# A change to a kernel

A Trainium2 kernel in raw Bass. Each change is traced through the code before it is run; then its result is given, and at the end why.

## The inputs

The reference program's inputs, by name, type and shape:

~~~text
x: float32 [4, 512, 256]
ctx_1024: float32 [4, 512, 256]
L0_attn_W_in: float32 [1024, 256]
L0_attn_conv_w: float32 [512, 4]
L0_attn_conv_b: float32 [512]
L0_attn_W_xproj: float32 [33, 512]
L0_attn_A_log: float32 [16]
L0_attn_D_param: float32 [512]
L0_attn_W_out: float32 [256, 512]
L0_xattn_ig_kernel: float32 [768, 4]
L0_xattn_ig_bias: float32 [4]
L0_xattn_fg_kernel: float32 [768, 4]
L0_xattn_fg_bias: float32 [4]
L0_xattn_outnorm_weight: float32 [4, 64]
L0_ffn_gate_w: float32 [256, 8]
L0_ffn_w1: float32 [8, 256, 1024]
L0_ffn_w2: float32 [8, 1024, 256]
L0_ffn_w3: float32 [8, 256, 1024]
~~~

## The kernel

This version passes the check below. Parts that the changes do not touch are left out, as marked.

~~~python
from contextlib import ExitStack
import concourse.bass as bass
from concourse import mybir
F32 = mybir.dt.float32
F32R = mybir.dt.float32r
BF16 = mybir.dt.bfloat16
I32 = mybir.dt.int32
ALU = mybir.AluOpType
ACT = mybir.ActivationFunctionType
AX_X = mybir.AxisListType.X
RMAX = bass.bass_isa.ReduceOp.max
P = 128
B, S, D = 4, 512, 256
T = B * S
NQ = S // P
NT = T // P
# ... lines 17 to 19 left out
NS, NSP = 16, 32
TAPS = 4
NX = 2 * NS + 1
CH = 32
NC = P // CH
H = 4
# ... lines 26 to 29 left out
NB = 48
REGION = T + P
ROW = D + 4
WCOLS = 2 * KD * F + (F // P) * D
SURE = 2 * T // P // 2
# ... lines 35 to 45 left out
ENDS = ((0, 2), (2, 4), (6, 4), (10, 4), (14, 2))
# ... lines 47 to 55 left out
def decoder_kernel(nc, x, xT, ctx, ctxT, w_inT, conv_w, conv_b, w_xT, a_log, d_param, w_outT, gate_k, gate_b,
                   outnorm, router_w, w_exp, out):
    slots = nc.dram_tensor("slots", [(E * REGION) + P, ROW], F32).ap()
    total = nc.dram_tensor("total", [T + P, D], F32).ap()
    yscan = nc.dram_tensor("scan_out", [P, B, NJ, S], F32).ap()
    coef = nc.dram_tensor("scan_coef", [S, 3 * B * NS], F32).ap()
    with ExitStack() as stack:
        def sb(name, cols, dt=F32):
            return stack.enter_context(nc.sbuf_tensor(name, [P, cols], dt))
        def sem(name):
            return stack.enter_context(nc.semaphore(name))
# ... lines 67 to 69 left out
        with ExitStack() as early:
            region1, region2, region3, region4 = (
                early.enter_context(nc.sbuf_tensor(f"region{k + 1}", [P, n], F32))[:, :] for k, n in enumerate((n1, n2, n3, n4)))
        with nc.sbuf_tensor("under_wstage", [P, n1 + n2 + n3], F32), nc.sbuf_tensor("wstage", [P, WCOLS], F32) as raw:
            wstage = raw[:, :]
        region1r = sb("experts_x", n1, F32R)
        bigr = sb("experts_w", n2 + n3 + n4, F32R)
        region3r = bigr[:, n2:n2 + n3]
        def carve(region, at, shape):
            n = 1
            for s in shape:
                n *= s
            v = region[:, at[0]:at[0] + n]
            at[0] += n
            names = "abcdef"[:len(shape)]
            if len(shape) == 1:
                return v
            return v.rearrange(f"p ({' '.join(names)}) -> p {' '.join(names)}",
                               **{c: s for c, s in zip(names[1:], shape[1:])})
        at = [0]
        winT = carve(region1, at, (KD, 2 * DI))
        cbuf = carve(region1, at, (CBUFS, S))
        at = [0]
# ... lines 93 to 98 left out
        at = [0]
# ... lines 100 to 114 left out
        at = [0]
        vaug = carve(region2, at, (NT, H, DV))
        ctxc = carve(region2, at, (KD, T))
        at = [0]
        xc = carve(region3, at, (NJ, T))
        at = [0]
# ... lines 121 to 129 left out
        at = [0]
# ... lines 131 to 143 left out
        def wslot(off):
            return bigr[:, bass.ds(off, 2 * WCOLS)]
        at = [0]
        xg = carve(region1, at, (2, ROW))
# ... lines 148 to 151 left out
        endTh = carve(region1r, at, (2, 4, P))
        endTl = carve(region1r, at, (2, 4, P))
        assert at[0] <= KD * 2 * DI + 4 * 516 + 2 * S
        at = [late]
        hTh = carve(region3r, at, (2, 4, P))
        hTl = carve(region3r, at, (2, 4, P))
        assert at[0] <= NJ * T, at
        ya = region2[:, 0:NT * D].rearrange("p (i d) -> p i d", d=D)
        woutT = sb("woutT", NJ * D)[:, :].rearrange("p (j d) -> p j d", j=NJ)
        convw = sb("convw", NJ * TAPS)[:, :].rearrange("p (j k) -> p j k", j=NJ)
        convb = sb("convb", NJ)
        dpar = sb("dpar", NJ)
        alog = sb("alog", NS)
        gk = sb("gk", 3 * KD * 2 * H)[:, :].rearrange("p (k g) -> p k g", k=3 * KD)
        gb = sb("gb", 2 * H)
# ... lines 167 to 173 left out
        since = sb("since", (NC - 1) * P)
# ... lines 175 to 180 left out
        mask_la = sb("mask_la", NC - 1)
        mask_ra = sb("mask_ra", NC - 1)
        eid = sb("eid", E)
        eoff = sb("eoff", E)
        tokid = sb("tokid", NT)
# ... lines 186 to 192 stand in the diff
        horner = carve(small, at, (NT,))
        xmax = carve(small, at, (NT,))
# ... lines 195 to 204 stand in the diff
        lfpre = carve(small, at, (B, NQ, H))
        av = carve(small, at, (NT, H))
        cumS = carve(small, at, (NT, H))
        emx = carve(small, at, (NT, H))
# ... lines 209 to 217 stand in the diff
        mrest = decay.rearrange("p a h t -> p (a h t)")[:, 0:S]
        mpart = prob.rearrange("p a h t -> p (a h t)")[:, 0:S // 2].bitcast(BF16)
        apad = carve(region1, at, (NT, NSP))
        hbuf = carve(region1, at, (NQ, H, DH))
        mS = carve(region1, [at[0] - NQ * D], (NQ, B, NSP))
        mrow = carve(region1, [at[0] - NQ * D + NQ * B * NSP], (S,))
        assert NQ * D >= NQ * B * NSP + S
        x2c = carve(region1, at, (NQ, KD, P))
        cmp16 = carve(region1, at, (E, NT))
        cmpb = carve(region1, at, (NB + 2, E))
        spare = [late + 2 * 2 * HALF]
        cmps = carve(region3, spare, (NB + 3, E))
        cmpe = carve(region3, spare, (NB, E))
# ... lines 231 to 238 left out
        at, flat = [0], xcol.rearrange("p k t -> p (k t)")
        hgrp = carve(flat, at, (2, NC, 2 * 4, CH))
        hmid = carve(flat, at, (2, NC, 2 * 4, CH))
        hend = hmid[:, 0].rearrange("p a c r -> p (a c r)").rearrange("p (u n) -> p u n", u=2)
        assert at[0] <= KD * T
        at = [0]
# ... lines 245 to 266 left out
        tab_n = sb("tab_n", 4, I32)
# ... lines 268 to 271 left out
        meta = sb("meta", 2 * 6)[:, :].rearrange("p (s c) -> p s c", s=2)
        kept = sb("kept", 2 * 2)[:, :].rearrange("p (s c) -> p s c", s=2)
# ... lines 274 to 279 left out
        bank = [stack.enter_context(nc.psum_tensor(f"bank{k}", [P, 512], F32)) for k in range(8)]
# ... lines 281 to 363 left out
        filled = [sem(f"bank{k}_filled") for k in range(8)]
        drained = [sem(f"bank{k}_drained") for k in range(8)]
        ld_taps, ld_conv, ld_x, ld_small, ld_ctx = (sem(f"{n}_loaded") for n in ("taps", "conv", "x", "small", "ctx"))
        ld_win, ld_xT = [sem(f"win{n}_loaded") for n in range(4)], [sem(f"xT{b}_loaded") for b in range(B)]
        consts_done = sem("consts_done")
        pool_step, dve_step, act_step = sem("pool_step"), sem("dve_step"), sem("act_step")
        tap_done, conv_done, xc_done = sem("tap_done"), sem("conv_done"), sem("xc_done")
        zs_done = sem("zs_done")
        vmin_done, exp_done, dtA_done = sem("vmin_done"), sem("exp_done"), sem("dtA_done")
        aneg_done = sem("aneg_done")
        bbar_done, cumexp_done = sem("bbar_done"), sem("cumexp_done")
        la_done, ra_done, factors_done, guard_in = (sem(n) for n in ("la_done", "ra_done", "factors_done", "guard_in_done"))
        guard_done, guard_red, bad_done, scan_checked = (sem(n) for n in ("guard_done", "guard_reduced", "bad_done", "scan_checked"))
        hst_done, y_ready, gated = sem("hst_done"), sem("y_ready"), sem("gated")
        x1_done, gk_done, mneg_done = sem("x1_done"), sem("gk_done"), sem("mneg_done")
        gabs_done, gexp_done, lf_done, a_done, mrow_done, z_done, args_done, fac_done = (sem(n) for n in (
            "gabs_done", "gln_done", "lf_done", "a_done", "mrow_done", "zsel_done", "args_done", "fac_done"))
        vones_done, kw_done, kw_first = sem("vones_done"), sem("kw_done"), sem("kw_first_done")
        prob_done, heads_done, resid_done, x2_done = (sem(n) for n in ("prob_done", "heads_done", "resid_done", "x2_done"))
        var_done, rs_done = sem("var_done"), sem("rs_done")
        scale2_done = sem("norm2_scale_done")
        picks_done, rexp_in, rexp_done, row_done, scattered, last_scattered = (sem(n) for n in (
            "picks_done", "router_exp_in", "router_exp_done", "row_done", "scattered", "last_scattered"))
        tables_done, events_done = sem("tables_done"), sem("events_done")
        fb_dma, fb_step, fb_gate, fb_out = (sem(f"fallback_{n}") for n in ("dma", "step", "gate", "out"))
        w_loaded, w_hi, w_ready, w_again, w_step = (sem(n) for n in ("w_loaded", "w_hi", "w_ready", "w_again", "w_step"))
        w_lo, w_part, w_rest, pool_gate, act_gate, sp_gate = (sem(n) for n in (
# ... lines 391 to 397 stand in the diff
             "xg_turned", "xgh_done", "xgT_done", "meta_step", "meta_done", "up_done", "silu_done", "mid_done", "h_turned",
             "hTh_done", "hTl_done", "down_done", "rid_done", "yout_done"))
        y_sent = [sem(f"y{s}_sent") for s in range(2)]
        total_set = sem("total_set")
        slots_cleared, first_loaded, first_silu, first_high = (sem(n) for n in (
            "slots_cleared", "first_loaded", "first_silu_done", "first_high_done"))
        y_back = [sem(f"yback{n}_loaded") for n in range(len(ENDS))]
        shift_done, fin_done, out_done = sem("shift_done"), sem("fin_done"), sem("out_done")
        def wait_filled(eng, item):
            k, n = place[item]
            eng.wait_ge(filled[k], n + 1)
        def wait_drained(eng, item):
            k, n = place[item]
            eng.wait_ge(drained[k], n + 1)
        def drain(item, ins):
            ins.then_inc(drained[place[item][0]], 1)
        def ps(item):
# ... lines 415 to 429 stand in the diff
            w_in, xk = w_inT.rearrange("(k p) m -> p k m", p=P), xT.rearrange("(k p) t -> p k t", p=P)
            def input_of(b):
                part = slice(b * S, (b + 1) * S)
                sp.dma_start(xcol[:, :, part], xk[:, :, part]).then_inc(ld_xT[b], 16)
            def weights_of(n, first, last):
                sp.dma_start(winT[:, :, first:last], w_in[:, :, first:last]).then_inc(ld_win[n], 16)
# ... lines 436 to 454 left out
            sp.dma_start(total[T:T + P, :], padrow[:, 0:D]).then_inc(total_set, 16)
# ... lines 456 to 469 left out
            def residual(u):
                first, n = UNITS[u]
                sp.wait_ge(x2_done, u + 1)
                sp.dma_start(total[first * P:(first + n) * P, :].rearrange("(i p) d -> p i d", p=P),
                             xtok[:, first:first + n, 0:D]).then_inc(total_set, 16)
            sp.dma_start(wstage, w_exp[0]).then_inc(w_loaded, 16)
            for u in range(2):
                residual(u)
            sp.wait_ge(w_ready, 1)
            sp.dma_start(wstage, w_exp[1]).then_inc(w_loaded, 16)
            for u in range(2, len(UNITS)):
                residual(u)
            sp.wait_ge(scattered, 16 * 2 * EARLY)
            sp.dma_start(fxg, slots[0:P, :]).then_inc(first_loaded, 16)
# ... lines 484 to 490 stand in the diff
            sp.wait_ge(events_done, 1)
            events = sp.value_load(tab_n[0:1, 2:3], min_val=2, max_val=E)
            def regroup(g, s):
                if not isinstance(g, int) or g >= 2:
                    sp.wait_ge(turned, 2 * g - 2)
                    sp.sem_inc(sp_gate, 1)
                sp.wait_ge(mid_done, 2 * g + 2)
                for c in range(NC):
                    sp.dma_start(hgrp[CH * c:CH * (c + 1), s].rearrange("p a q r -> p (a q r)"),
                                 hmid[:, s, c].rearrange("p q r -> p (q r)")).then_inc(grouped[s], 16)
            def expert_of(n):
                return sp.value_load(tab_ev[0:1, bass.ds(n, 1)], min_val=0, max_val=E - 1)
            def load_up(e, half):
                part = slice(half * UP_PART, (half + 1) * UP_PART)
                sp.dma_start(wstage[:, part], w_exp[bass.ds(e, 1)].squeeze(0)[:, part]).then_inc(w_up_loaded, 16)
            def load_down(e):
                sp.dma_start(wstage[:, ACT_PART:], w_exp[bass.ds(e, 1)].squeeze(0)[:, ACT_PART:]).then_inc(w_down_loaded, 16)
            def event_of(g):
                return sp.value_load(tab_event[0:1, bass.ds(g, 1)], min_val=1, max_val=E - 1)
            def load_ahead(g):
                begun = sp.value_load(tab_load[0:1, bass.ds(g, 1)], min_val=0, max_val=7)
                far = not isinstance(g, int) or g > 3
                with sp.If(begun > 0):
                    for n in range(2 if far else 1):
                        with sp.If((begun & (1 << n)) > 0):
                            event = event_of(g - (n + 1))
                            e = expert_of(event + 2)
                            sp.wait_ge(w_low_up, 2 * event + n)
                            load_up(e, n)
                    if far:
                        with sp.If((begun & 4) > 0):
                            event = event_of(g - 3)
                            e = expert_of(event + 2)
                            sp.wait_ge(w_ready, event + 2)
                            load_down(e)
            sp.wait_ge(y_sent[1], 16)
            regroup(0, 0)
            regroup(1, 1)
            with sp.If(events > 2):
                sp.wait_ge(w_ready, 2)
# ... lines 531 to 534 left out
            with sp.If(events > 2):
                load_down(expert_of(2))
            load_ahead(2)
            def pair(p):
                regroup(2 * p - 1, 1)
# ... lines 540 to 550 stand in the diff
            for u, (first, n) in enumerate(ENDS):
                sp.dma_start(ya[:, first:first + n, :], rows_of(total, u)).then_inc(y_back[u], 16)
            for u, (first, n) in enumerate(ENDS):
# ... lines 554 to 559 stand in the diff
                n[0] += 1
                ins.then_inc(fb_step, 1)
                pool.wait_ge(fb_step, n[0])
            dst = coef.rearrange("(q p) (w b n) -> w b p q n", p=P, w=3, b=B)
            for w, src in enumerate((abar[:, :, 0:NS], bbar, xdbl[:, :, NS:2 * NS])):
# ... lines 565 to 579 left out
            with pool.Fori(0, S // per) as it:
                pool.dma_start(fb_c, coef.rearrange("(c s) w -> c (s w)", s=per)[bass.ds(it, 1), :]
                               .squeeze(0).partition_broadcast(P)).then_inc(fb_dma, 16)
                pool.wait_ge(fb_dma, 16 * 3 * B + 16 * (it + 1))
                for s in range(per):
# ... lines 585 to 595 left out
                    pool.sem_inc(fb_gate, 1)
# ... lines 597 to 602 left out
                pool.sem_inc(fb_gate, 1)
                pool.dma_start(yscan.rearrange("p b j t -> p (b j) t")[:, :, bass.ds(it * per, per)],
                               fb_y.rearrange("p b j t -> p (b j) t")).then_inc(fb_out, 16)
                pool.wait_ge(fb_out, 16 * (it + 1))
# ... lines 607 to 609 left out
        def _(pool):
            count = [0]
            def link(ins):
                count[0] += 1
                ins.then_inc(pool_step, 1)
                pool.wait_ge(pool_step, count[0])
# ... lines 616 to 668 left out
            asked = [0]
            def rsqrt(n, at=0):
                asked[0] += 1
                pool.wait_ge(var_done, asked[0])
                pool.tensor_tensor(rsy[:, at:at + n], rsv[:, at:at + n], neghalf.to_broadcast([P, n]), ALU.pow).then_inc(rs_done, 1)
# ... lines 674 to 688 left out
            def head_weights(u):
                pool.wait_ge(heads_done, u + 1)
                first, n = UNITS[u]
                rows = hbuf[:, first % NQ:first % NQ + n].rearrange("p q h d -> p q (h d)")
# ... lines 693 to 738 left out
            pool.indirect_dma_start(out=total, out_offset=bass.IndirectOffsetOnAxis(ap=frid[:, 0:1], axis=0),
                                    in_=fyout, in_offset=None, compute_op=ALU.add).then_inc(y_sent[1], 16)
# ... lines 741 to 748 left out
            with pool.If(e > 1):
                pool.dma_start(wstage, w_exp[bass.ds(e, 1)].squeeze(0)).then_inc(w_again, 16)
                pool.wait_ge(w_again, 16)
                pool.tensor_tensor(hi_of(slot_at[1]), wstage, bc(zero[:, 0], 1, [P, WCOLS]), ALU.add).then_inc(w_step, 1)
                pool.wait_ge(w_step, 1)
                pool.tensor_tensor(lo_of(slot_at[1]), wstage, hi_of(slot_at[1]).bitcast(F32), ALU.subtract).then_inc(w_step, 1)
                pool.wait_ge(w_step, 2)
            pool.sem_inc(w_low_up, 1)
            pool.sem_inc(w_ready, 1)
            def event_of(g):
                return pool.value_load(tab_event[0:1, bass.ds(g, 1)], min_val=1, max_val=E - 1)
            def next_off(g):
                return pool.value_load(tab_noff[0:1, bass.ds(g, 1)], min_val=0, max_val=max(slot_at))
            def low_up(g):
                event, off = event_of(g), next_off(g)
                pool.wait_ge(w_hi, event + 2)
                pool.sem_inc(pool_gate, 1)
# ... lines 766 to 769 left out
            def split_down(g):
                event, off = event_of(g), next_off(g)
                pool.wait_ge(w_low_up, 2 * event + 1)
                pool.wait_ge(w_down_loaded, 16 * event)
                pool.wait_ge(down_done, 2 * g)
                pool.sem_inc(pool_gate, 1)
                pool.tensor_tensor(hi_of(off)[:, ACT_PART:], wstage[:, ACT_PART:], bc(zero[:, 0], 1, [P, WCOLS - ACT_PART]),
                                   ALU.add).then_inc(w_rest, 1)
                pool.wait_ge(w_rest, event)
                pool.sem_inc(pool_gate, 1)
                pool.tensor_tensor(lo_of(off)[:, ACT_PART:], wstage[:, ACT_PART:], hi_of(off).bitcast(F32)[:, ACT_PART:],
                                   ALU.subtract).then_inc(w_ready, 1)
            def send_block(g, s):
                pool.wait_ge(y_sent[1 - s], 8 * (g + s) if s else 8 * g + 16)
                pool.wait_ge(yout_done, g + 1)
                pool.sem_inc(pool_gate, 1)
                pool.indirect_dma_start(out=total, out_offset=bass.IndirectOffsetOnAxis(ap=rid[:, s:s + 1], axis=0),
                                        in_=yout[:, s], in_offset=None, compute_op=ALU.add).then_inc(y_sent[s], 16)
            def begins(g):
                return pool.value_load(tab_first[0:1, bass.ds(g, 1)], min_val=0, max_val=1) > 0
            def pair(p):
                for s in range(2):
# ... lines 792 to 794 left out
                    if not isinstance(g, int) or g >= 2:
                        send_block(g - 2, s)
                        with pool.If(begins(g - 1)):
                            split_down(g - 1)
                    with pool.If(begins(g)):
# ... lines 800 to 811 stand in the diff
                j = n % NJ
                wait_filled(act, ("xp", n))
                if n == 0:
                    act.wait_ge(ld_taps, 16 * 2)
                if n >= CBUFS:
                    act.wait_ge(xc_done, n - CBUFS + 1)
                act.activation(cbuf[:, n % CBUFS], ps(("xp", n))[:, :], ACT.Identity, bias=convb[:, j:j + 1],
                               scale=convw[:, j, TAPS - 1:TAPS]).then_inc(tap_done, 1)
# ... lines 820 to 827 left out
            def input_sums(b):
# ... lines 829 to 831 left out
                drain(("xdT", b), act.copy(xdT, ps(("xdT", b))[:, :]))
            def by_tokens(b):
                for q in range(NQ):
                    i = NQ * b + q
                    wait_filled(act, ("xt", i))
                    drain(("xt", i), act.copy(xct(b, q), ps(("xt", i))[:, :]))
# ... lines 838 to 854 left out
            act.activation(expv, horner, ACT.Exp).then_inc(exp_done, 1)
# ... lines 856 to 896 left out
            rows = slice(0, (B - 1) * NSP)
# ... lines 898 to 923 left out
                    ins = act.copy(hs[r, b % 2, :, :, par, :], ps(("H", b))[r, 0:(NQ - 1) * 2 * DV].rearrange(
                        "p (c h d) -> p c h d", c=NQ - 1, h=2))
                drain(("H", b), ins)
            def decays(i):
# ... lines 928 to 930 left out
                for h in range(H):
                    ins = act.activation(decay[:, i % 2, h, :], ps(("nm", i))[:, h * P:(h + 1) * P], ACT.Exp,
                                         bias=av[:, i, h:h + 1])
# ... lines 934 to 945 left out
            def weigh_keys(b, some):
# ... lines 947 to 952 left out
                for n in some:
                    s, c = pairs[n]
                    for h in range(H):
                        ins = act.activation(kw[:, n, h, :], vaug[:, NQ * b + s, h, 0:DH], ACT.Identity,
                                             scale=fac[:, NQ - 1 + n, b, h:h + 1])
                if n == len(pairs) - 1:
                    ins.then_inc(kw_done, 1)
            def norm2_apply(u):
                first, n = UNITS[u]
                act.wait_ge(scale2_done, u + 1)
                for i in range(first, first + n):
                    row = xtok[:, i, 0:D]
# ... lines 965 to 993 left out
            for u in range(2):
                wait_filled(act, ("fhT", u))
                act.copy(fhTh[:, u], ps(("fhT", u))[:, :].rearrange("p (c t) -> p c t", t=P)).then_inc(first_high, 1)
            wait_filled(act, ("num", NT - 1))
            act.wait_ge(w_loaded, 32)
            act.copy(hi_of(slot_at[1]), wstage).then_inc(w_hi, 1)
            def slot_of(g):
                return act.value_load(tab_slot[0:1, bass.ds(g, 1)], min_val=0, max_val=E * REGION)
            def load_rows(g, s):
                slot = slot_of(g)
                act.wait_ge(xg_turned, g - 1)
                act.sem_inc(act_gate, 1)
                act.wait_ge(meta_done, g - 1)
                act.dma_start(xg[:, s], slots[bass.ds(slot, P), :]).then_inc(xg_loaded[s], 16)
            def silu(g, u):
                act.wait_ge(up_done, 2 * g + (u + 1))
                act.activation(gsil[:, u], bank[2 * u][:, :], ACT.Silu).then_inc(sil_done, 1)
            def high_turned(g, u):
                act.wait_ge(turned, 2 * g + (u + 1))
# ... lines 1013 to 1018 stand in the diff
                    off = act.value_load(tab_noff[0:1, bass.ds(g, 1)], min_val=0, max_val=max(slot_at))
                    act.wait_ge(up_done, 2 * g)
                    act.wait_ge(w_up_loaded, 32 * event)
                    act.sem_inc(act_gate, 1)
                    act.copy(hi_of(off)[:, 0:ACT_PART], wstage[:, 0:ACT_PART]).then_inc(w_hi, 1)
            def pair(p):
                for s in range(2):
                    g = 2 * p + s
                    silu(g, 0)
                    if isinstance(g, int) and g == 0:
                        silu(g, 1)
# ... lines 1030 to 1035 left out
                        continue
                    load_rows(g + 2, s)
                    silu(g, 1)
                    for u in range(2):
                        high_turned(g - 1, u)
# ... lines 1041 to 1061 stand in the diff
            def link(ins):
                count[0] += 1
                ins.then_inc(dve_step, 1)
                dve.wait_ge(dve_step, count[0])
# ... lines 1066 to 1068 left out
            def convolve(n):
# ... lines 1070 to 1079 left out
                dve.sem_inc(drained[place[("xp", n)][0]], 1)
# ... lines 1081 to 1119 left out
            dve.sem_inc(drained[place["cumB"][0]], 1)
# ... lines 1121 to 1143 left out
                    ins = dve.tensor_copy(hst[:, 0], ps(("S", 0))[:, :])
                else:
                    ins = dve.scalar_tensor_tensor(hst[:, q], hst[:, q - 1], dec[:, q:q + 1], ps(("S", q))[:, :],
                                                   ALU.mult, ALU.add)
# ... lines 1148 to 1171 left out
            asked = [0]
# ... lines 1173 to 1181 left out
            def norm_stats(first, n, eps, at, rows=xtok):
                for k in range(n):
                    ins = dve.bn_stats(stats[:, at + k, :], rows[:, first + k, 0:D])
                link(ins)
                for k in range(n):
                    ins = dve.bn_aggr(mv[:, at + k, :], stats[:, at + k, :])
                link(ins)
                return ask(mv[:, at:at + n, 1], eps, at)
            def norm_apply(first, n, at, asked_as):
                dve.wait_ge(rs_done, asked_as)
                for k in range(n):
                    row = xtok[:, first + k, 0:D]
# ... lines 1194 to 1263 left out
            rend = ps("R")[:, :].rearrange("p (q b n) -> p q b n", q=NQ, b=B)
# ... lines 1265 to 1344 left out
            def head_weights(u):
                first, n = UNITS[u]
                rows = hbuf[:, first % NQ:first % NQ + n].rearrange("p q h d -> p q (h d)")
# ... lines 1348 to 1469 left out
            def first_meta():
                first, rest_of, weight, row = (fmeta[:, n:n + 1] for n in range(4))
# ... lines 1472 to 1489 left out
            def row_meta(g, s):
                m = meta[:, s]
                first, rest = m[:, 0:1], m[:, 1:2]
                done = [g * 3]
                def chain(ins):
                    done[0] = done[0] + 1
                    ins.then_inc(meta_step, 1)
                    dve.wait_ge(meta_step, done[0])
                dve.wait_ge(xg_loaded[s], 8 * (g - s) + 16)
                chain(dve.tensor_scalar(first, xg[:, s, D + 1:D + 2], eblk[:, bass.ds(g, 1)], None, ALU.is_equal))
                if isinstance(g, int) and g == 0:
                    trash = padrow[:, D:D + 1]
                    link(dve.tensor_scalar(m[:, 5:6], xg[:, s, D:D + 1], trash, leading[:, 0:1], ALU.subtract, ALU.mult))
                    dve.tensor_scalar(m[:, 3:4], m[:, 5:6], trash, None, ALU.add)
                else:
                    dve.tensor_scalar(m[:, 3:4], xg[:, s, D:D + 1], 1.0, None, ALU.mult)
                chain(dve.tensor_scalar(rest, first, -1.0, 1.0, ALU.mult, ALU.add))
                chain(dve.tensor_scalar(rest, rest, xg[:, s, D + 3:D + 4], None, ALU.mult))
                dve.tensor_scalar(m[:, 4:5], xg[:, s, D + 2:D + 3], first, rest, ALU.mult, ALU.add).then_inc(meta_done, 1)
            def rows(g, s):
                src = bank[7][:, 0:D].rearrange("p (k t) -> p k t", k=KD)
                dve.wait_ge(xg_turned, g + 1)
                dve.tensor_copy(xTh[:, s], src).then_inc(xgh_done, 1)
                dve.wait_ge(xgh_done, g + 1)
                dve.tensor_tensor(xTl[:, s], src, xTh[:, s].bitcast(F32), ALU.subtract).then_inc(xgT_done, 1)
# ... lines 1515 to 1573 left out
            def keep_meta(g, s):
                dve.wait_ge(meta_done, g + 1)
                if not isinstance(g, int) or g >= 2:
                    dve.wait_ge(yout_done, g - 1)
                dve.tensor_scalar(kept[:, s, 0:1], meta[:, s, 3:4], 1.0, None, ALU.mult)
                dve.tensor_scalar(kept[:, s, 1:2], meta[:, s, 4:5], 1.0, None, ALU.mult).then_inc(meta_kept, 1)
            def middle(g, s, u):
                dve.wait_ge(sil_done, 2 * g + (u + 1))
                by_part = "p (c a r) -> p c a r"
                dve.tensor_tensor(hmid[:, s, :, 4 * u:4 * u + 4].rearrange("p a c r -> p c a r"),
                                  gsil[:, u].rearrange(by_part, a=NC, r=CH),
                                  bank[2 * u + 1][:, :].rearrange(by_part, a=NC, r=CH), ALU.mult).then_inc(mid_done, 1)
            def turn(g, s, u):
                if u == 0:
                    dve.wait_ge(grouped[s], 32 * (g - s) + 64)
                if not isinstance(g, int) or g:
                    dve.wait_ge(hTl_done, 2 * g + (u - 1))
                dve.transpose(bank[4 + u][:, :].rearrange("p (c r a) -> p c a r", a=NC, r=CH),
                              hgrp[:, s, :, 4 * u:4 * u + 4].rearrange("p a c r -> p c a r")).then_inc(turned, 1)
            def low_turned(g, u, turned_in, high, low):
                dve.wait_ge(hTh_done, 2 * g + (u + 1))
                dve.tensor_tensor(low[:, u], turned_in[:, :].rearrange("p (c t) -> p c t", t=P), high[:, u].bitcast(F32),
                                  ALU.subtract).then_inc(hTl_done, 1)
            def weigh(g, s, down_in=6):
                dve.wait_ge(meta_kept, g + 1)
                if not isinstance(g, int) or g >= 2:
                    dve.wait_ge(y_sent[s], 8 * (g - s) + 16 * s)
                dve.tensor_copy(rid[:, s:s + 1], kept[:, s, 0:1]).then_inc(rid_done, 1)
                dve.wait_ge(rid_done, g + 1)
                dve.wait_ge(down_done, 2 * g + 2)
                dve.tensor_scalar(yout[:, s], bank[down_in][:, 0:D], kept[:, s, 1:2], None, ALU.mult).then_inc(yout_done, 1)
            def pair(p):
                for s in range(2):
                    g = 2 * p + s
                    if isinstance(g, int) and g == 0:
                        middle(g, s, 0)
                        rows(g + 1, 1 - s)
                        row_meta(g + 1, 1 - s)
                        middle(g, s, 1)
                        continue
                    rows(g + 1, 1 - s)
                    middle(g, s, 0)
                    keep_meta(g - 1, 1 - s)
                    row_meta(g + 1, 1 - s)
                    middle(g, s, 1)
                    for u in range(2):
                        turn(g - 1, 1 - s, u)
                    for u in range(2):
                        low_turned(g - 1, u, bank[4 + u], hTh, hTl)
                    if not isinstance(g, int) or g >= 2:
# ... lines 1624 to 1645 stand in the diff
            def claim(item):
                k, n = place[item]
                if n:
                    pe.wait_ge(drained[k], n)
                return bank[k]
# ... lines 1651 to 1703 left out
            def total(item, h, left, last=False):
# ... lines 1705 to 1997 left out
            def first_up(u):
                wait_drained(pe, "fxT")
                pe.wait_ge(w_ready, 1)
# ... lines 2001 to 2008 left out
            def turn_rows(g, s):
                pe.wait_ge(xg_loaded[s], 8 * (g - s) + 16)
                if isinstance(g, int) and g == 0:
                    wait_drained(pe, ("f3", 1))
                else:
                    pe.wait_ge(xgT_done, g)
                for k in range(KD):
                    mm = pe.transpose(bank[7][:, k * P:(k + 1) * P], xg[:, s, k * P:(k + 1) * P], ident[:, :])
                mm.then_inc(xg_turned, 1)
# ... lines 2018 to 2046 left out
            def moving(off, part, col, n):
                at = part * WCOLS + col
                return wslot(off)[:, at:at + n]
            def up(g, s, u, off):
                pe.wait_ge(xgT_done, g + 1)
                if not isinstance(g, int) or g:
                    pe.wait_ge(mid_done, 2 * g + (u - 1))
                for m in range(2):
                    for k in range(KD):
                        for a, w in THREE:
                            mm = pe.matmul(bank[2 * u + m][:, :], (xTh, xTl)[a][:, s, k, :],
# ... lines 2058 to 2068 stand in the diff
                                       moving(off, w, 2 * KD * F + (4 * u + c) * D, D),
                                       start=(u == 0 and c == 0 and a + w == 0), stop=(u == 1 and c == 3 and a == 1))
                mm.then_inc(down_done, 1)
            def last_turn(u):
                pe.wait_ge(hend_done, u + 1)
                for c in range(4):
                    mm = pe.transpose(bank[2 * u][:, c * P:(c + 1) * P], hend[:, u, c * P:(c + 1) * P], ident[:, :])
                mm.then_inc(end_turned, 1)
            def event_of(g):
                return pe.value_load(tab_event[0:1, bass.ds(g, 1)]) & (E - 1)
            def offset_of(event):
                return ((event & 1) * (slot_at[1] - slot_at[0]) + slot_at[0]).with_bounds(min_val=0, max_val=max(slot_at))
            def pair(p):
                for s in range(2):
                    g = 2 * p + s
                    if isinstance(g, int) and g == 0:
                        up(g, s, 0, slot_at[0])
                        wait_drained(pe, "fy")
                        turn_rows(g + 1, 1 - s)
                        up(g, s, 1, slot_at[0])
                        pe.wait_ge(tables_done, 1)
                        continue
                    event = event_of(g)
                    off = offset_of(event)
                    pe.wait_ge(w_ready, event + 1)
                    up(g, s, 0, off)
                    turn_rows(g + 1, 1 - s)
                    up(g, s, 1, off)
                    if isinstance(g, int) and g == 1:
                        continue
                    off = offset_of(event_of(g - 2))
                    for u in range(2):
# ... lines 2101 to 2116 stand in the diff
    import numpy as np
    import concourse.bacc as bacc
    from concourse.bass_utils import run_bass_kernel_spmd
    a = {k: np.asarray(v) for k, v in inputs.items()}
    x, ctx = (a[k].reshape(T, D) for k in ("x", "ctx_1024"))
    w1, w3 = (a[k].reshape(E, KD, P, F).transpose(0, 2, 1, 3).reshape(E, P, KD * F) for k in ("L0_ffn_w1", "L0_ffn_w3"))
    w2 = a["L0_ffn_w2"].reshape(E, F // P, P, D).transpose(0, 2, 1, 3).reshape(E, P, (F // P) * D)
    laid = {
        "x": x, "xT": x.T, "ctx": ctx, "ctxT": ctx.T,
        "w_inT": a["L0_attn_W_in"].T, "conv_w": a["L0_attn_conv_w"], "conv_b": a["L0_attn_conv_b"].reshape(NJ, P).T,
        "w_xT": a["L0_attn_W_xproj"].T, "a_log": a["L0_attn_A_log"], "d_param": a["L0_attn_D_param"].reshape(NJ, P).T,
        "w_outT": a["L0_attn_W_out"].T,
        "gate_k": np.concatenate([a["L0_xattn_ig_kernel"], a["L0_xattn_fg_kernel"]], axis=1),
# ... lines 2130 to 2143 left out
~~~

## The check

Each version is built for the chip and then run in the instruction-level simulator with its race detector on. The run must end, and the outputs must be finite and agree with the reference within bounds. A version can fail by a data race, a semaphore race, a deadlock, NaN or inf, wrong values, a read of memory that it has not written, or a refusal by the build. The simulator fills memory that was never written with NaN and refuses most reads of bytes that still belong to an earlier tile.

## Change 1, to the kernel above

~~~diff
--- before.py
+++ after.py
@@ -186,7 +186,7 @@
         steps128 = sb("steps128", NT)
         blkid = sb("blkid", NB + 2)
         padrow = sb("padrow", ROW)
-        small = sb("small", 997)
+        small = sb("small", 1017)
         at = [0]
         dtv = carve(small, at, (NT,))
         expv = carve(small, at, (NT,))
@@ -195,10 +195,10 @@
         guard = carve(small, at, (2,))
         guardall = carve(small, at, (2,))
         dec = carve(small, at, (NQ,))
-        stats = carve(small, at, (NQ * H, 6))
-        mv = carve(small, at, (NQ * H, 2))
-        rsv = carve(small, at, (NQ * H,))
-        rsy = carve(small, at, (NQ * H,))
+        stats = carve(small, at, (NT + 2, 6))
+        mv = carve(small, at, (NT + 2, 2))
+        rsv = carve(small, at, (NT + 2,))
+        rsy = carve(small, at, (NT + 2,))
         gt = carve(small, at, (NT, 2 * H))
         lfa = carve(small, at, (NT, H))
         lfb = carve(small, at, (NT, H))
@@ -209,9 +209,10 @@
         fac = carve(small, at, (9, B, H))
         den = carve(small, at, (NQ, H))
         neghalf = carve(small, at, (1,))
-        shift = horner[:, 0:B * NQ]
+        shift = sb("shift", NT + 2)
+        rid_end = sb("rid_end", 2, I32)
         scale2, shift2 = dtv, expv
-        assert at[0] <= 997, at
+        assert at[0] <= 1017, at
         bad = sb("bad", 1, I32)
         at = [0]
         mneg = carve(region1, at, (NQ, H, P // 2)).bitcast(BF16)
@@ -391,7 +392,9 @@
             "w_lo", "w_part", "w_rest", "pool_gate", "act_gate", "sp_gate"))
         w_up_loaded, w_down_loaded, w_low_up = (sem(n) for n in ("w_up_loaded", "w_down_loaded", "w_low_up"))
         xg_loaded = [sem(f"xg{s}_loaded") for s in range(2)]
-        meta_kept, hend_done, end_turned = sem("meta_kept"), sem("hend_done"), sem("end_turned")
+        meta_kept, hend_done, end_turned, rid_end_done, rows_sent = (sem(n) for n in (
+            "meta_kept", "hend_done", "end_turned", "rid_end_done", "rows_sent"))
+        gathered = [sem(f"end{s}_gathered") for s in range(2)]
         grouped = [sem(f"h{s}_grouped") for s in range(2)]
         (xg_turned, xgh_done, xgT_done, meta_step, meta_done, up_done, sil_done, mid_done, turned, hTh_done, hTl_done, down_done,
          rid_done, yout_done) = (sem(n) for n in (
@@ -415,15 +418,16 @@
             return bank[place[item][0]]
         def bc(ap, axis, shape):
             return ap.unsqueeze(axis).to_broadcast(shape)
-        def all_pairs(eng, pair):
+        def all_pairs(eng, pair, last_pair):
             more = eng.value_load(tab_n[0:1, 3:4], min_val=0, max_val=NB // 2 - SURE)
             with eng.Fori(0, (NB // 2 - SURE) // 2) as group:
                 with eng.If(more - group * 2 > 0):
                     with eng.Fori(0, 2) as it:
                         with eng.If(more - group * 2 - it > 0):
                             pair(group * 2 + it + 2)
-            with eng.Fori(0, SURE - 2) as it:
+            with eng.Fori(0, SURE - 3) as it:
                 pair(it + (more + 2))
+            last_pair(more + (SURE - 1))
         block = stack.enter_context(nc.Block())
         @block.sync
         def _(sp):
@@ -484,7 +488,6 @@
             sp.wait_ge(scattered, 16 * 2 * LEAD)
             sp.dma_start(xg[:, 0], slots[P:2 * P, :]).then_inc(xg_loaded[0], 16)
             sp.wait_ge(tables_done, 1)
-            npair = sp.value_load(tab_n[0:1, 0:1], min_val=SURE, max_val=NB // 2)
             slot = sp.value_load(tab_slot[0:1, 1:2], min_val=0, max_val=E * REGION)
             sp.wait_ge(last_scattered, 16 * 2 * (NT - LEAD))
             sp.dma_start(xg[:, 1], slots[bass.ds(slot, P), :]).then_inc(xg_loaded[1], 16)
@@ -540,11 +543,11 @@
                 load_ahead(2 * p - 1)
                 regroup(2 * p, 0)
                 load_ahead(2 * p)
-            all_pairs(sp, pair)
+            all_pairs(sp, pair, pair)
+            even = sp.value_load(tab_n[0:1, 1:2], min_val=2 * SURE - 2, max_val=NB - 2)
             for s in range(2):
-                for landed, count in ((xg_loaded[s], 16 * npair + 16), (y_sent[s], 16 * npair + 16 * s)):
-                    sp.wait_ge(landed, count)
-                    sp.sem_inc(sp_gate, 1)
+                sp.wait_ge(y_sent[s], 8 * even + 16 * s)
+                sp.sem_inc(sp_gate, 1)
             def rows_of(t, u):
                 first, n = ENDS[u]
                 return t[first * P:(first + n) * P, :].rearrange("(i p) d -> p i d", p=P)
@@ -554,6 +557,7 @@
                 sp.wait_ge(fin_done, u + 1)
                 sp.dma_start(rows_of(out, u), ya[:, first:first + n, :]).then_inc(out_done, 16)
             sp.wait_ge(out_done, 16 * len(ENDS))
+            sp.wait_ge(rows_sent, 16 * 2)
         def scan_step_by_step(pool):
             n = [0]
             def link(ins):
@@ -800,12 +804,27 @@
                         low_up(g)
             pair(0)
             pair(1)
-            all_pairs(pool, pair)
+            all_pairs(pool, pair, pair)
             last = pool.value_load(tab_n[0:1, 1:2], min_val=2 * SURE - 2, max_val=NB - 2) + 1
-            send_block(last - 1, 0)
-            send_block(last, 1)
+            pool.wait_ge(xg_turned, last + 1)
+            pool.sem_inc(pool_gate, 1)
+            pool.wait_ge(meta_done, last + 1)
+            pool.sem_inc(pool_gate, 1)
+            pool.wait_ge(y_sent[1], 8 * (last + 1))
+            pool.sem_inc(pool_gate, 1)
+            pool.wait_ge(rid_end_done, 1)
+            for s in range(2):
+                pool.indirect_dma_start(out=xg[:, s, 0:D], out_offset=None, in_=total,
+                                        in_offset=bass.IndirectOffsetOnAxis(ap=rid_end[:, s:s + 1], axis=0)).then_inc(gathered[s], 16)
             for first, n in ENDS:
                 rsqrt(n, first)
+            rsqrt(2, NT)
+            pool.wait_ge(out_done, 16 * len(ENDS))
+            pool.wait_ge(fin_done, len(ENDS) + 1)
+            for s in range(2):
+                pool.indirect_dma_start(out=out, out_offset=bass.IndirectOffsetOnAxis(ap=rid_end[:, s:s + 1], axis=0),
+                                        in_=xg[:, s, 0:D], in_offset=None, bounds_check=T - 1,
+                                        oob_is_err=False).then_inc(rows_sent, 16)
         @block.scalar
         def _(act):
             def conv_in(n):
@@ -1013,6 +1032,13 @@
                 if not isinstance(g, int) or g:
                     act.wait_ge(down_done, 2 * g + (u - 1))
                 act.copy(hTh[:, u], bank[4 + u][:, :].rearrange("p (c t) -> p c t", t=P)).then_inc(hTh_done, 1)
+            def plain(last, u):
+                act.wait_ge(mid_done, 2 * last + (u + 1))
+                act.copy(hend[:, u].rearrange("p (c a r) -> p c a r", a=NC, r=CH),
+                         hmid[:, 1, :, 4 * u:4 * u + 4].rearrange("p a c r -> p c a r")).then_inc(hend_done, 1)
+            def high_end(u):
+                act.wait_ge(end_turned, u + 1)
+                act.copy(endTh[:, u], bank[2 * u][:, :].rearrange("p (c t) -> p c t", t=P)).then_inc(hTh_done, 1)
             def high_up(g):
                 with act.If(act.value_load(tab_first[0:1, bass.ds(g, 1)], min_val=0, max_val=1) > 0):
                     event = act.value_load(tab_event[0:1, bass.ds(g, 1)], min_val=1, max_val=E - 1)
@@ -1041,21 +1067,36 @@
                     high_up(g)
             pair(0)
             pair(1)
-            all_pairs(act, pair)
-            last = (act.value_load(tab_n[0:1, 1:2], min_val=2 * SURE - 2, max_val=NB - 2) + 1)
-            for u in range(2):
-                act.wait_ge(mid_done, 2 * last + (u + 1))
-                act.copy(hend[:, u].rearrange("p (c a r) -> p c a r", a=NC, r=CH),
-                         hmid[:, 1, :, 4 * u:4 * u + 4].rearrange("p a c r -> p c a r")).then_inc(hend_done, 1)
-            for u in range(2):
-                act.wait_ge(end_turned, u + 1)
-                act.copy(endTh[:, u], bank[2 * u][:, :].rearrange("p (c t) -> p c t", t=P)).then_inc(hTh_done, 1)
+            def last_pair(p):
+                g = 2 * p
+                for u in range(2):
+                    silu(g, u)
+                for u in range(2):
+                    high_turned(g - 1, u)
+                high_up(g)
+                last = g + 1
+                silu(last, 0)
+                act.wait_ge(grouped[0], 32 * g + 64)
+                act.sem_inc(act_gate, 1)
+                plain(last, 0)
+                for u in range(2):
+                    high_turned(g, u)
+                silu(last, 1)
+                high_end(0)
+                plain(last, 1)
+                high_end(1)
+            all_pairs(act, pair, last_pair)
             for u, (first, n) in enumerate(ENDS):
                 act.wait_ge(shift_done, u + 1)
                 for k in range(first, first + n):
                     row = ya[:, k, :]
                     ins = act.activation(row, row, ACT.Identity, bias=shift[:, k:k + 1], scale=rsy[:, k:k + 1])
                 ins.then_inc(fin_done, 1)
+            act.wait_ge(shift_done, len(ENDS) + 1)
+            for k in range(2):
+                row = xg[:, k, 0:D]
+                ins = act.activation(row, row, ACT.Identity, bias=shift[:, NT + k:NT + k + 1], scale=rsy[:, NT + k:NT + k + 1])
+            ins.then_inc(fin_done, 1)
         @block.vector
         def _(dve):
             count = [0]
@@ -1624,22 +1665,54 @@
                         weigh(g - 2, s)
             pair(0)
             pair(1)
-            all_pairs(dve, pair)
+            def last_pair(p):
+                g = 2 * p
+                last = g + 1
+                rows(last, 1)
+                middle(g, 0, 0)
+                keep_meta(g - 1, 1)
+                row_meta(last, 1)
+                middle(g, 0, 1)
+                for u in range(2):
+                    turn(g - 1, 1, u)
+                for u in range(2):
+                    low_turned(g - 1, u, bank[4 + u], hTh, hTl)
+                weigh(g - 2, 0)
+                middle(last, 1, 0)
+                keep_meta(g, 0)
+                dve.wait_ge(meta_done, last + 1)
+                dve.tensor_copy(rid_end[:, 0:1], meta[:, 0, 3:4])
+                dve.tensor_copy(rid_end[:, 1:2], meta[:, 1, 3:4]).then_inc(rid_end_done, 1)
+                for u in range(2):
+                    turn(g, 0, u)
+                for u in range(2):
+                    low_turned(g, u, bank[4 + u], hTh, hTl)
+                weigh(g - 1, 1)
+                middle(last, 1, 1)
+                keep_meta(last, 1)
+                for u in range(2):
+                    low_turned(last, u, bank[2 * u], endTh, endTl)
+            all_pairs(dve, pair, last_pair)
             last = dve.value_load(tab_n[0:1, 1:2], min_val=2 * SURE - 2, max_val=NB - 2) + 1
-            keep_meta(last, 1)
-            for u in range(2):
-                low_turned(last, u, bank[2 * u], endTh, endTl)
-            weigh(last - 1, 0)
-            weigh(last, 1, 1)
-            for u in range(len(ENDS) + 1):
+            def whole_rows(g, s, down_in):
+                dve.wait_ge(meta_kept, g + 1)
+                dve.wait_ge(down_done, 2 * g + 2)
+                dve.wait_ge(gathered[s], 16)
+                link(dve.scalar_tensor_tensor(xg[:, s, 0:D], bank[down_in][:, 0:D], kept[:, s, 1:2], xg[:, s, 0:D],
+                                              ALU.mult, ALU.add))
+            for u in range(len(ENDS) + 2):
                 if u < len(ENDS):
                     first, n = ENDS[u]
                     dve.wait_ge(y_back[u], 16)
                     norm_stats(first, n, 1e-5, first, ya)
+                elif u == len(ENDS):
+                    whole_rows(last - 1, 0, 1)
+                    whole_rows(last, 1, 6)
+                    norm_stats(0, 2, 1e-5, NT, xg)
                 if u:
-                    first, n = ENDS[u - 1]
+                    first, n = ENDS[u - 1] if u <= len(ENDS) else (NT, 2)
                     n = slice(first, first + n)
-                    dve.wait_ge(rs_done, asked[0] - (1 if u < len(ENDS) else 0))
+                    dve.wait_ge(rs_done, asked[0] - (1 if u <= len(ENDS) else 0))
                     dve.scalar_tensor_tensor(shift[:, n], mv[:, n, 0], -1.0, rsy[:, n], ALU.mult, ALU.mult).then_inc(shift_done, 1)
         @block.tensor
         def _(pe):
@@ -2058,11 +2131,11 @@
                                            moving(off, w, m * KD * F + k * F + u * HALF, HALF),
                                            start=(k == 0 and a + w == 0), stop=(k == KD - 1 and a == 1))
                 mm.then_inc(up_done, 1)
-            def down(g, u, off, high, low, into=6):
+            def down(g, u, off, high, low, into=6, free=None):
                 pe.wait_ge(hTh_done, 2 * g + (u + 1))
                 pe.wait_ge(hTl_done, 2 * g + (u + 1))
                 if into == 6 and u == 0 and (not isinstance(g, int) or g):
-                    pe.wait_ge(yout_done, g)
+                    pe.wait_ge(yout_done, g if free is None else free)
                 for c in range(4):
                     for a, w in THREE:
                         mm = pe.matmul(bank[into][:, 0:D], (high, low)[a][:, u, c, :],
@@ -2101,16 +2174,36 @@
                         down(g - 2, u, off, hTh, hTl)
             pair(0)
             pair(1)
-            all_pairs(pe, pair)
-            last = pe.value_load(tab_n[0:1, 1:2], min_val=2 * SURE - 2, max_val=NB - 2) + 1
-            off = offset_of(event_of(last - 1))
-            down(last - 1, 0, off, hTh, hTl)
-            for u in range(2):
-                last_turn(u)
-            down(last - 1, 1, off, hTh, hTl)
-            off = offset_of(event_of(last))
-            for u in range(2):
-                down(last, u, off, endTh, endTl, 1)
+            def last_pair(p):
+                g = 2 * p
+                last = g + 1
+                event = event_of(g)
+                off = offset_of(event)
+                pe.wait_ge(w_ready, event + 1)
+                up(g, 0, 0, off)
+                turn_rows(last, 1)
+                up(g, 0, 1, off)
+                off = offset_of(event_of(g - 2))
+                for u in range(2):
+                    down(g - 2, u, off, hTh, hTl)
+                event = event_of(last)
+                off = offset_of(event)
+                pe.wait_ge(w_ready, event + 1)
+                up(last, 1, 0, off)
+                off = offset_of(event_of(g - 1))
+                for u in range(2):
+                    down(g - 1, u, off, hTh, hTl)
+                off = offset_of(event_of(last))
+                up(last, 1, 1, off)
+                last_turn(0)
+                off = offset_of(event_of(g))
+                for u in range(2):
+                    down(g, u, off, hTh, hTl, 1)
+                last_turn(1)
+                off = offset_of(event_of(last))
+                for u in range(2):
+                    down(last, u, off, endTh, endTl, 6, g)
+            all_pairs(pe, pair, last_pair)
 _INS = ["x", "xT", "ctx", "ctxT", "w_inT", "conv_w", "conv_b", "w_xT", "a_log", "d_param", "w_outT", "gate_k", "gate_b",
         "outnorm", "router_w", "w_exp"]
 def kernel(**inputs):
~~~

### Trace

1. Hunks in order.
- `small` grows 997 to 1017; `stats`, `mv`, `rsv`, `rsy` get NT+2 rows; `shift` leaves `horner` for its own tensor; `rid_end` (I32) is new.
- New semaphores: `rid_end_done`, `rows_sent`, `gathered[2]`.
- `all_pairs` runs SURE-3 closing trips, then `last_pair`.
- SP: `npair` goes, the `xg_loaded` waits go, and the `y_sent` counts come from `tab_n[1]`. The `ya` loads therefore start earlier. A final wait on `rows_sent` is added.
- Pool: the last two `send_block` calls become two gathers of `total` into `xg`, a sixth `rsqrt`, and two scatters to `out`.
- Act, DVE and PE: a `last_pair` each. Block last-1 goes down into bank 1, block last into bank 6. `whole_rows` and a sixth norm group follow.

2. Sizes. (6+2+1+1)*18 = 180 against 160, so +20 gives 1017, matching the assert. Shift slices reach 18 = NT+2. The added SBUF is about 40 columns, and the full total cannot be formed from the printed lines.

3. Trips. SURE = 2*2048/128/2 = 16. Pairs 0 and 1, then 2..more+1, then 13 trips more+2..more+14, then more+15. The total is more+16 pairs. Block `last` is 2*(more+15)+1, which agrees with `tab_n[1]`+1. With more = 0, last = 31 and g = 30.

4. Are all earlier sends in `total` before the gather? Pool's last `pair` sends 28 and 29. `y_sent[1]` has 16 from the first block plus 15 odd blocks (1..29), 256 in all; the wait is 8*(31+1) = 256. `send_block(29, 1)` already waited `y_sent[0]` >= 8*30 = 240, which is the 15 even blocks. SP waits 8*30 = 240 and 8*30+16 = 256. Full counts mean that the data landed, as the Trainium skill's DMA page requires.

5. Gather into `xg`. PE reads end at `xg_turned` >= 32 and DVE metadata reads at `meta_done` >= 32; both are waited. Act issues no `load_rows` in `last_pair`; the preceding pair loaded 30 and 31. `rid_end` is copied after `meta_done` 32, from `meta[:, 0]` (block 30) and `meta[:, 1]` (block 31), and signalled by the later of two in-order DVE instructions. `total` has T+P rows, so a trash index is still in bounds.

6. PE banks with g = 30. `up(31,1,0)` waits `mid_done` >= 61, which is `middle(30,..,0)`. `up(31,1,1)` waits 62. Can `down(30)` overwrite bank 1 while `middle(31,1,0)` reads it? `last_turn(0)` comes first and waits `hend_done` 1, which follows `plain(31,0)`, which waited `mid_done` 63. Bank 1 is free then, and bank 0 too, since its silu preceded that middle. Bank 2 is covered by `hend_done` 2. `down(31)` into bank 6 waits `yout_done` >= 30, which is `weigh(29)`. PE writes no bank that `whole_rows` reads after the counts 62 and 64.

7. `hend` is `hmid[:, 0]`. Its readers are the regroup DMAs of block 30: `grouped[0]` = 64*16 = 1024 and Act waits 32*30+64 = 1024. `hmid[:, 1]` was released by `turn(29, 1, 0)` waiting on `grouped[1]`, before `middle(31,1,0)`. For `gsil`, each silu follows the `up` that waited for the middle of block 30.

8. Deadlock walk.
- PE runs up(30), turn_rows(31), down(28), up(31,0), down(29), up(31,1), last_turn(0), down(30), last_turn(1), down(31).
- DVE runs middle(30), turn(29), low_turned(29), weigh(28), middle(31,0), turn(30), low_turned(30), weigh(29), middle(31,1), then the end halves.
- Act's `high_turned(30,u)` needs `down_done` 59+u, from down(29), which precedes. Besides DVE's own `low_turned(29)`, `turn(30)` needs only SP's regroup. `high_end(0)` comes after `silu(31,1)`, which PE supplies earlier. `plain(31,1)` follows DVE's middle, and DVE waits for `high_end(0)` only after that middle.
- `hTh_done` reaches 61, 62, 63, 64 in the waited order. No cycle appears.

9. Act drops `high_up(last)` while Pool keeps `low_up(last)`. Could Pool wait for a missing `w_hi`? Only if `tab_first[last]` is 1, which would ask for a following event's weights. The table lines are left out.

10. Kept metadata. `keep_meta(30,0)` waits `yout_done` 29, after `weigh(28)`. `keep_meta(31,1)` waits 30, after `weigh(29)`. `kept[:, 0]` and `kept[:, 1]` hold blocks 30 and 31 when `whole_rows` reads them. Its operands are one PSUM tensor, one SBUF tensor and an SBUF scalar, within the one-PSUM-input rule of the Trainium skill's PSUM page.

11. Norm loop u = 0..6. At u = 5 the sixth request is made and the wait is asked-1. At u = 6 the wait is asked. `shift_done` reaches 6, as Act waits, and `fin_done` reaches 6, as Pool waits. Pool's rsqrt order is five groups, then two columns at NT, matching.

12. Scatter to `out` waits for all five `out_done`, so plain rows have landed. Trash rows exceed T-1 and are dropped. Could one token lie in both last blocks, losing one contribution and writing one row twice? `split_down(b)` needs `down_done` 2b, and PE needs its result before `down(b-1)` if the next event starts at b+1. A one-block event followed by another that refills a slot would hang, so events appear padded to two blocks. The last two blocks then belong to one expert, or one of them is padding. Table construction is left out.

13. `ya` is `region2[:, 0:NT*D]`, the first 4096 columns under `bigr`. The SP load now runs while `up(31)` and `down(30)`, `down(31)` still read a weight slot. Do they overlap? A slot is 2*WCOLS = 12288 columns if F = 1024. Act's write of `slot_at[1]` waits for ("num", NT-1), so that slot may lie over attention data such as `vaug`. If it starts at column 0 this is a race on the last event's up weights. The definition of `slot_at`, n2 and `late` are left out, so neither reading can be settled here.

14. Weighing. Counts, banks, metadata and the peeled order close. The riskiest new access is the early `ya` load, ordered after `total`'s adds by `sp.wait_ge(y_sent[s], 8 * even + 16 * s)` but against the weight slots only by placement that is not printed. The riskiest access with printed closure is bank 1 under `down(g)`, closed by `pe.wait_ge(hend_done, u + 1)`. No printed line establishes a fault, so a pass is forecast, with a data race through `ya` as the main alternative.

Verdict before the run: it passes the check (chance of passing: 60 in 100).

### Result

The version failed with a data race.

~~~text
RaceCondition: Single-core race (core 0)
WRITE(region2) without proper synchronization with prior op READ(experts_w) which is PE instruction #2795, but this WRITE is only synchronized with PE instructions through #2792. The current op is SDMA packets on HWDGE queue of SP (qSPDynamicHW) engines 0,1,2,3,4,5,6,7,8,9,10,11,12,13,14,15 (#203 on engine 0).
Prior Instruction I-10596 :  PE Matmult out=[dt.float32@bank2_set:[[512, 128], [1, 512]]] in=[dt.float32r@experts_w_set:R[PE_tmp_10586][[34880, 128], [1, 512]], dt.float32r@experts_x_set+1288:[[5136, 128], [1, 128]]] start_tensor_calc=False stop_tensor_calc=False tile_size=(128, 128) tile_position=(0, 0) 
Current Instruction I-1325 :  SP DMACopy out=[dt.float32@region2_set+512:[[8256, 128], [256, 4], [1, 256]]] in=[dt.float32@total_set+65536:[[256, 128], [32768, 4], [1, 256]]] queue=qSPDynamicHW mode=Copy oob_is_err=True cce_op=AluOpType.bypass single_packet=False ant_dge_precooked=True  update:S[yback1_loaded]+=16
~~~

## Trying a fix

Step 13 found it: `yback1` writes `region2` from column 512 while PE #2795 reads `experts_w` into bank2, the second half of `up(last)`; SP is ordered only through PE #2792. One repair is to make SP await the last `up_done` before loading `ya`.

~~~diff
--- before.py
+++ after.py
@@ -549,4 +549,6 @@
                 sp.wait_ge(y_sent[s], 8 * even + 16 * s)
                 sp.sem_inc(sp_gate, 1)
+            sp.wait_ge(up_done, 2 * even + 4)
+            sp.sem_inc(sp_gate, 1)
             def rows_of(t, u):
                 first, n = ENDS[u]
~~~

Block `even + 1` ends `up` at `up_done` 2 * even + 4, 64 for block 31, so every up-weight read precedes the `ya` loads. Down weights start at slot column 2 * KD * F, 4096 with F = 1024, where `ya` ends, so they need no wait. PE reaches that count without SP's loads, so no cycle appears. The remaining risk is a fault hidden in the reordered tail or the final gathers and scatters. Chance of passing: 84 in 100.

The patched version passed the check.

The pass bears out the missing order before the `ya` loads; the patched version was not run on a chip. The wait cures the race and keeps the new tail. It gives up the overlap of the loads with `up(last, 1, 1, off)`. With a slot at column 0, which the left-out `slot_at` would have to confirm, `ENDS[0]` covers only columns 0 to 511, read by `up(last, 1, 0, off)`, so the new wait could likely stand after that first load.

## Why change 1 failed

The race message states the rule: SP's DMA into `region2` must be ordered after the PE's reads of the same bytes as `experts_w`. In the passing kernel the counts of 16*16 = 256 and 272 on `y_sent` needed the sends of blocks 30 and 31, hence every PE read of their weights.

A chip could give wrong values: the Trainium skill's architecture page calls unsynchronised access to the same memory a real hazard, and weights could be overwritten before use. Not run there.

The trace in hindsight. Step 13 reached the place and left it open: "so neither reading can be settled here". Step 14 then turned that into "No printed line establishes a fault". The ordering half was provable: step 4 had already computed 240 and 256, and step 8 had `up(31,1)` after `down(29)`, so no SP wait covered that `up`.

For the overlap, step 13 named the column 0 case but gave its own clue too little weight. Act waits for `("num", NT - 1)` before `act.copy(hi_of(slot_at[1]), wstage)`, and `vaug` is carved first in `region2`, over whose bytes `bigr` lies, as step 13 says. That wait makes sense if the slot lies over attention data. The larger `y_sent` counts taken from `npair` also deserved a question: what did they protect besides `total`?

Step 12's hang follows from the printed waits and the order of the PE's calls; that the tables pad each event to two blocks is an inference, since their construction is left out. The counts in steps 4 and 8 that decide the case hold.

To carry over. When a change weakens a completion wait because the data no longer needs it, list the buffers the following DMA overwrites and find what still orders it after their last readers. Here the `y_sent` counts had also protected a weight slot lying under `ya`.
